# A change to a kernel

A Trainium2 kernel in Tile for eight cores. Each change is traced through the code before it is run; then its result is given, and at the end why.

## The inputs

From the reference program:

~~~python
kernel_name = 'mk_vit_tower_d1_tok_img1024_r4_df9e49'
~~~

The reference program's inputs, by name, type and shape, before any split over the cores:

~~~text
x: bfloat16 [64, 3, 224, 224]
L0_tok_W: bfloat16 [256, 768]
L0_tok_b: bfloat16 [256]
L0_attn_log_A: bfloat16 [256]
L0_attn_W_B: bfloat16 [256, 256]
L0_attn_b_B: bfloat16 [256]
L0_attn_W_C: bfloat16 [256, 256]
L0_attn_b_C: bfloat16 [256]
L0_attn_W_D: bfloat16 [256, 256]
L0_attn_b_D: bfloat16 [256]
L0_attn_log_dt: bfloat16 [1]
L0_ffn_in_proj_w: bfloat16 [768, 256]
L0_ffn_in_proj_b: bfloat16 [768]
L0_ffn_out_proj_w: bfloat16 [256, 256]
L0_ffn_out_proj_b: bfloat16 [256]
L0_ffn_ln1_g: bfloat16 [256]
L0_ffn_ln1_b: bfloat16 [256]
L0_ffn_ln2_g: bfloat16 [256]
L0_ffn_ln2_b: bfloat16 [256]
L0_ffn_wg: bfloat16 [256, 8]
L0_ffn_w1: bfloat16 [8, 256, 1024]
L0_ffn_b1: bfloat16 [8, 1024]
L0_ffn_w2: bfloat16 [8, 1024, 256]
L0_ffn_b2: bfloat16 [8, 256]
~~~

## The kernel

This version passes the check below. Parts that the changes do not touch are left out, as marked.

~~~python
import numpy as np
import concourse.bass as bass
import concourse.tile as tile
from concourse import mybir
from concourse.libnrt import ArmIdentity, PhysicalAddress, get_dma_mask_from_physical
from concourse.kernels.custom_comms.mesh import (
    tile_mesh_allgather_device,
    tile_mesh_alltoall_device,
)
F32, F16, BF = mybir.dt.float32, mybir.dt.float16, mybir.dt.bfloat16
AF, ALU, AX = mybir.ActivationFunctionType, mybir.AluOpType, mybir.AxisListType
G8 = [list(range(8))]
CAP, NT, NC, NP, NQ = 1568, 196, 26, 13, 208
EPS = 1e-5
GROUPS = [(0, 2), (2, 5), (5, 9), (9, 13)]
FIN = [(0, 2), (2, 5), (5, 7), (7, 9), (9, 11), (11, 13)]
def input_shard_spec():
    ax = ("core_a", "core_b", "hbm")
    return {
        "x": (ax, None, None, None),
        "L0_ffn_w1": (ax, None, None),
        "L0_ffn_b1": (ax, None),
        "L0_ffn_w2": (ax, None, None),
        "L0_ffn_b2": (ax, None),
    }
def _consts():
    k = np.arange(128)[:, None]
    m = np.arange(128)[None, :]
    ident = k == m
# ... lines 30 to 34 left out
    e01 = (k < 2) & (m >= 0)
    f16 = np.concatenate([ident, row, first, tri, dup, blk, e01, e01, e01, e01], 1).astype(np.float16)
    tab = np.zeros((8, 32), np.float32)
    for c in range(8):
        tab[c, 0:13] = [1.0 if 26 * c + 2 * t < NT else 0.0 for t in range(13)]
        tab[c, 16:24] = [1.0 if cc < c else 0.0 for cc in range(8)]
    return f16, tab
def kernel(tc, ins, outs):
    nc = tc.nc
    V, S, P, T, Q = nc.vector, nc.scalar, nc.gpsimd, nc.tensor, nc.sync
    ins = {k: v[:] for k, v in ins.items()}
    out = outs[0][:]
    big_np, tab_np = _consts()
    big_d = nc.inline_tensor(big_np, name="cst_big")
    tab_d = nc.inline_tensor(tab_np, name="cst_tab")
    hsnd = nc.dram_tensor("hsnd", [8, 8, NC, 256], BF)
    hrcv = nc.dram_tensor("hrcv", [8, 8, NC, 256], BF)
    gdr = nc.dram_tensor("gdr", [4, 32, 128], F16)
    pid = nc.sync.partition_id()
    with tc.sbuf_pool(name="const", bufs=1) as cp:
        A = tc.tile_pool(name="pa", bufs=1)
        ap_ = A.__enter__()
        big = cp.tile([128, 1280], F16, name="big")
        Q.dma_start(out=big[:, 0:128], in_=big_d[:, 0:128])
        x = ins["x"]
        xt = [ap_.tile([126, 3584], BF, name=f"X{t}") for t in range(3)]
        def load_x(t):
            n = 3 if t < 2 else 2
            xsrc = x[3 * t:3 * t + n].rearrange("i c (gh pr) w -> (i c gh) (pr w)", pr=16)
            for h in range(2):
                Q.dma_start(out=xt[t][0:n * 42, h * 1792:(h + 1) * 1792], in_=xsrc[:, h * 1792:(h + 1) * 1792])
        def load_rows(name, key, rows, pool=cp):
            t = pool.tile([128, rows // 128, ins[key].shape[-1]], BF, name=name)
            Q.dma_start(out=t[:], in_=ins[key].rearrange("(h p) k -> p h k", p=128))
            return t
        br = cp.tile([128, 4, 256], BF, name="br")
        P.memset(br[:], 0.0)
        def brow(slot, r, key):
            Q.dma_start(out=br[r:r + 1, slot, :], in_=ins[key].unsqueeze(0))
        def col(name, key, n):
            t = cp.tile([128, n // 128], BF, name=name)
            src = ins[key]
            src = src if src.ndim == 1 else src[0]
            Q.dma_start(out=t[:], in_=src.rearrange("(h p) -> p h", p=128))
            return t
        def bcast(name, key, n):
            t = cp.tile([128, n], BF, name=name)
            Q.dma_start(out=t[:], in_=ins[key].unsqueeze(0).partition_broadcast(128))
            return t
        Wsb = load_rows("Wsb", "L0_tok_W", 256, ap_)
        load_x(0)
        brow(0, 0, "L0_tok_b")
        Q.dma_start(out=big[:, 128:1280], in_=big_d[:, 128:1280])
        load_x(1)
        WB = load_rows("WB", "L0_attn_W_B", 256, ap_)
        WD = load_rows("WD", "L0_attn_W_D", 256, ap_)
        WC = load_rows("WC", "L0_attn_W_C", 256, ap_)
        brow(1, 0, "L0_attn_b_B")
        brow(2, 0, "L0_attn_b_C")
        brow(2, 1, "L0_attn_b_D")
        ldt = bcast("ldt", "L0_attn_log_dt", 1)
        lAc = col("lAc", "L0_attn_log_A", 256)
        load_x(2)
        WI = load_rows("WI", "L0_ffn_in_proj_w", 768, ap_)
        WO = load_rows("WO", "L0_ffn_out_proj_w", 256, ap_)
        WG = load_rows("WG", "L0_ffn_wg", 256)
        w1 = ap_.tile([128, 2, 1024], BF, name="w1")
        Q.dma_start(out=w1[:], in_=ins["L0_ffn_w1"][0].rearrange("(h p) k -> p h k", p=128))
        w2 = ap_.tile([128, 8, 256], BF, name="w2")
        Q.dma_start(out=w2[:], in_=ins["L0_ffn_w2"][0].rearrange("(h p) k -> p h k", p=128))
        inb = col("inb", "L0_ffn_in_proj_b", 768)
        g1c = col("g1c", "L0_ffn_ln1_g", 256)
        b1nc = col("b1nc", "L0_ffn_ln1_b", 256)
        brow(3, 0, "L0_ffn_out_proj_b")
        eb1 = col("eb1", "L0_ffn_b1", 1024)
        eb2 = col("eb2", "L0_ffn_b2", 256)
        g1b = bcast("g1b", "L0_ffn_ln1_g", 256)
        b1b = bcast("b1b", "L0_ffn_ln1_b", 256)
        g2b = bcast("g2b", "L0_ffn_ln2_g", 256)
        b2b = bcast("b2b", "L0_ffn_ln2_b", 256)
        tab = cp.tile([128, 32], F32, name="tab")
        Q.dma_start(out=tab[:], in_=tab_d[bass.ds(pid, 1), :].partition_broadcast(128))
        ident = big[:, 0:128]
        mrow = big[:, 128:256]
        mfirst = big[:, 256:384]
        mtri = big[:, 384:512]
        mdup = big[:, 512:640]
        e01 = big[:, 768:1280]
        identb = cp.tile([128, 128], BF, name="identb")
        V.tensor_copy(out=identb[:], in_=ident)
        nidentb = cp.tile([128, 128], BF, name="nidentb")
        V.tensor_scalar(nidentb[:], ident, -1.0, None, op0=ALU.mult)
        mh = cp.tile([128, 4], F32, name="mh")
        V.memset(mh[:], -0.5)
        def ln_scalars(pool, mv, n, w, tag, std=None):
            r = pool.tile([128, 3, 4], F32, tag=tag, name=tag)
            V.tensor_scalar(r[:n, 2, 0:w], mv[:, :, 1], EPS, None, op0=ALU.add)
            P.tensor_tensor(out=r[:n, 0, 0:w], in0=r[:n, 2, 0:w], in1=mh[:n, 0:w], op=ALU.pow)
            V.scalar_tensor_tensor(r[:n, 1, 0:w], mv[:, :, 0], -1.0, r[:n, 0, 0:w], op0=ALU.mult, op1=ALU.mult)
            if std is not None:
                V.tensor_tensor(out=std, in0=r[:n, 2, 0:w], in1=r[:n, 0, 0:w], op=ALU.mult)
            return r
        Vb = cp.tile([128, NC, 2, 128], F16, name="Vb")
        P.memset(Vb[:], 0.0)
        oh = cp.tile([128, 16, 8], F16, name="oh")
        pref = cp.tile([128, 8], F32, name="pref")
# ... lines 141 to 143 left out
        for g in range(4):
            gt = cp.tile([128, 16, 8], F16, name=f"gmp{g}")
            P.memset(gt[:], 0.0)
            gmp.append(gt)
        zr = cp.tile([128, 64, 2, NC], F16, name="zr")
        hh = cp.tile([128, NP, 256], BF, name="hh")
        W12 = cp.tile([128, 8, 514], F16, name="W12")
        WIT = cp.tile([128, 2, 768], BF, name="WIT")
        WOT = cp.tile([128, 2, 256], BF, name="WOT")
        wgs = cp.tile([128, 2, 8], F16, name="wgs")
        wgb = cp.tile([128, 8], F32, name="wgb")
        B12 = cp.tile([128, 4, 256], F16, name="B12")
        OBR = cp.tile([128, 256], F16, name="OBR")
        QT = cp.tile([128, 2, NP * 128], F16, name="QT")
        KT = cp.tile([128, 2, NP * 128], F16, name="KT")
        inb32 = cp.tile([128, 6], F32, name="inb32")
        g1c32 = cp.tile([128, 2], F32, name="g1c32")
        with tc.psum_pool(name="psa", bufs=3) as ps, tc.tile_pool(name="wk", bufs=3) as wp:
            def tp(dt=BF):
                return ps.tile([128, 1024], dt, tag="tp", name="tp")
            def mm():
                return ps.tile([128, 512], F32, tag="mm", name="mm", bufs=5)
            WT = ap_.tile([128, 3, 2, 256], BF, name="WT")
            XT = ap_.tile([128, 2, 4768], BF, name="XT")
            V.memset(XT[:, :, 4704:4768], 0.0)
            for q, js in ((0, (0, 1)), (1, (2,))):
                t = tp()
                for a, j in enumerate(js):
                    for h in range(2):
                        for e in range(2):
                            o = ((a * 2 + h) * 2 + e) * 128
                            T.transpose(t[:, o:o + 128], Wsb[:, e, j * 256 + h * 128:j * 256 + h * 128 + 128], identb[:])
                S.copy(out=WT[:, js[0]:js[-1] + 1].rearrange("p j h e -> p (j h e)"), in_=t[:, 0:len(js) * 512])
            XR = []
            for t in range(3):
                n = 126 if t < 2 else 84
                xr = ap_.tile([126, 2, 14, 128], BF, name=f"XR{t}")
                for h in range(2):
                    V.tensor_copy(out=xr[:n, h].rearrange("p g (r c) -> p g r c", r=8),
                                  in_=xt[t][:n, h * 1792:(h + 1) * 1792].rearrange("p (r g c) -> p g r c", r=8, g=14))
                XR.append(xr)
            def patches(t, h):
                n = 126 if t < 2 else 84
                for b in range(2):
                    pt = tp()
                    for w in range(7):
                        T.transpose(pt[:, w * n:(w + 1) * n], XR[t][:n, h, b * 7 + w, :], identb[:n, :n])
                    dst = XT[:, h, t * 1764:t * 1764 + n * 14].rearrange("p (a g) -> p a g", g=14)[:, :, b * 7:b * 7 + 7]
                    (V.tensor_copy if b and t == 0 else S.copy)(out=dst, in_=pt[:, 0:7 * n].rearrange("p (g a) -> p a g", g=7))
            def transposed(dst, src, ro, scale=None):
                for k in range(2):
                    pt = tp()
                    for r in range(ro):
                        T.transpose(pt[:, r * 128:(r + 1) * 128], src[:, r, k * 128:(k + 1) * 128], identb[:])
                    if scale is not None:
                        V.tensor_scalar(dst[:, k, :], pt[:, :ro * 128], scale, None, op0=ALU.mult)
                    else:
                        S.copy(out=dst[:, k, :], in_=pt[:, :ro * 128])
            WBT = ap_.tile([128, 2, 256], BF, name="WBT")
            WDT = ap_.tile([128, 2, 256], BF, name="WDT")
            WCT = ap_.tile([128, 2, 256], F16, name="WCT")
            coef = ap_.tile([128, 2, 2 * NQ], F32, name="coef")
            dt = cp.tile([128, 1], F32, name="dt")
            Ab = cp.tile([128, 2], F32, name="Ab")
            def ssm_weights():
                S.activation(out=dt[:], in_=ldt[:], func=AF.Exp)
                S.activation(out=Ab[:], in_=lAc[:], func=AF.Exp)
                V.tensor_scalar(Ab[:], Ab[:], dt[:], None, op0=ALU.mult)
                S.activation(out=Ab[:], in_=Ab[:], func=AF.Exp, scale=-1.0)
                P.memset(coef[:], 0.0)
                for h in range(2):
                    for i in range(2):
                        c = coef[:, h, i * NQ + 1:(i + 1) * NQ]
                        V.tensor_scalar(c, c, Ab[:, h:h + 1], None, op0=ALU.add)
                transposed(WBT, WB, 2)
                transposed(WDT, WD, 2)
                transposed(WCT, WC, 2, dt[:])
            u = ap_.tile([104, 8, 2, 256], F16, name="u")
            st1 = ap_.tile([104, 8, 2, 2], F32, name="st1")
            std1 = ap_.tile([104, 8, 2], F32, name="std1")
            dstd = ap_.tile([104, 8, 2, 104], F16, name="dstd")
            uT = ap_.tile([128, 2, 8, NQ], F16, name="uT")
            xs = ap_.tile([128, 2, 8, NQ], F16, name="xs")
            zsend = ap_.tile([128, 8, 8, 2, NC], F16, name="zsend")
            hs = ap_.tile([104, 8, 2, 256], BF, name="hs")
            def stats(dst_mv, src, n):
                b6 = wp.tile([128, 6], F32, tag="b6", name="b6", bufs=4)
                V.bn_stats(out=b6[:n, :], in_=src)
                V.bn_aggr(out=dst_mv, in_=b6[:n, :])
            def embed_a(img):
                m = mm()
                for hf in range(2):
                    o = m[:104, hf * 256:(hf + 1) * 256]
                    T.matmul(o, lhsT=e01[:, 0:104], rhs=br[:, 0, :], start=True, stop=False)
                    for k in range(6):
                        j, h = k % 3, k // 3
                        c0 = img * 588 + hf * 312 + j
                        T.matmul(o, lhsT=XT[:, h, c0:c0 + 310:3], rhs=WT[:, j, h, :], start=False, stop=(k == 5))
                for hf in range(2):
                    o = m[:104, hf * 256:(hf + 1) * 256]
                    stats(st1[:, img, hf, :], o, 104)
                r = ln_scalars(wp, st1[:, img], 104, 2, "ra", std1[:, img, :])
                for hf in range(2):
                    S.activation(out=u[:, img, hf, :], in_=m[:104, hf * 256:(hf + 1) * 256], func=AF.Identity, scale=r[:104, 0, hf:hf + 1], bias=r[:104, 1, hf:hf + 1])
                for hf in range(2):
                    P.tensor_scalar(dstd[:, img, hf, :], ident[:104, :104], std1[:, img, hf:hf + 1], None, op0=ALU.mult)
            def embed_b(img):
                t = tp(F16)
                for k in range(2):
                    for hf in range(2):
                        T.transpose(t[:, k * NQ + hf * 104:k * NQ + hf * 104 + 104], u[:, img, hf, k * 128:(k + 1) * 128], ident[:104, :104])
                V.tensor_copy(out=uT[:, :, img, :], in_=t[:, 0:2 * NQ].rearrange("p (k n) -> p k n", k=2))
            def scan(b):
                for h in range(2):
                    m = mm()
                    T.matmul(m[:, 0:2 * NQ], lhsT=br[:, 1, h * 128:(h + 1) * 128], rhs=e01[:, 0:2 * NQ], start=True, stop=False)
                    for k in range(2):
                        T.matmul(m[:, 0:2 * NQ], lhsT=WBT[:, k, h * 128:(h + 1) * 128], rhs=uT[:, k, 2 * b:2 * b + 2, :].rearrange("p a n -> p (a n)"), start=False, stop=(k == 1))
                    V.tensor_tensor_scan(out=xs[:, h, 2 * b:2 * b + 2, :].rearrange("p a n -> p (a n)"), data0=coef[:, h, :], data1=m[:, 0:2 * NQ], initial=0.0, op0=ALU.mult, op1=ALU.add)
            ZS = {}
            def out_a(img):
                m = mm()
                mv = wp.tile([104, 2, 2], F32, tag="mv", name="mv")
                for hf in range(2):
                    o = m[:104, hf * 256:(hf + 1) * 256]
                    n0 = hf * 104
                    T.matmul(o, lhsT=e01[:, 0:104], rhs=br[:, 2, :], start=True, stop=False)
                    T.matmul(o, lhsT=dstd[:, img, hf, :], rhs=u[:, img, hf, :], start=False, stop=False)
                    for k in range(2):
                        T.matmul(o, lhsT=uT[:, k, img, n0:n0 + 104], rhs=WDT[:, k, :], start=False, stop=False)
                    for k in range(2):
                        T.matmul(o, lhsT=xs[:, k, img, n0:n0 + 104], rhs=WCT[:, k, :], start=False, stop=(k == 1))
                for hf in range(2):
                    stats(mv[:, hf, :], m[:104, hf * 256:(hf + 1) * 256], 104)
                r = ln_scalars(wp, mv[:], 104, 2, "ra")
                zs = wp.tile([104, 2, 256], F16, tag="zs", name="zs")
                for hf in range(2):
                    S.activation(out=zs[:, hf, :], in_=m[:104, hf * 256:(hf + 1) * 256], func=AF.Identity, scale=r[:104, 0, hf:hf + 1], bias=r[:104, 1, hf:hf + 1])
                for hf in range(2):
                    S.activation(out=hs[:, img, hf, :], in_=m[:104, hf * 256:(hf + 1) * 256], func=AF.Identity, bias=st1[:, img, hf, 0:1])
                    Q.dma_start(out=hsnd[4 * hf:4 * hf + 4, img], in_=hs[:, img, hf, :])
                ZS[img] = zs
            def out_b(img):
                zs = ZS[img]
                tt = tp(F16)
                for k in range(2):
                    for hf in range(2):
                        T.transpose(tt[:, k * NQ + hf * 104:k * NQ + hf * 104 + 104], zs[:, hf, k * 128:(k + 1) * 128], ident[:104, :104])
                V.tensor_copy(out=zsend[:, :, img].rearrange("p c k n -> p k c n"), in_=tt[:, 0:2 * NQ].rearrange("p (k c n) -> p k c n", k=2, c=8))
            w12m = cp.tile([128, 514], F16, name="w12m")
            w1T = ap_.tile([128, 8, 256], BF, name="w1T")
            def merged_a():
                for q in range(2):
                    t = tp()
                    for k in range(2):
                        for f in range(4):
                            T.transpose(t[:, f * 256 + k * 128:f * 256 + k * 128 + 128], w1[:, k, (q * 4 + f) * 128:(q * 4 + f + 1) * 128], identb[:])
                    S.copy(out=w1T[:, q * 4:q * 4 + 4, :].rearrange("p f d -> p (f d)"), in_=t[:])
            def merged_b():
                for k in range(2):
                    m = mm()
                    for f in range(8):
                        T.matmul(m[:, 0:256], lhsT=w1T[:, f, k * 128:(k + 1) * 128], rhs=w2[:, f, :], start=(f == 0), stop=(f == 7))
                    V.tensor_scalar(w12m[:, k * 256:(k + 1) * 256], m[:, 0:256], g1c32[:, k:k + 1], None, op0=ALU.mult)
                hb = mm()
                for f in range(8):
                    for k in range(2):
                        T.matmul(hb[:, f:f + 1], lhsT=w1[:, k, f * 128:(f + 1) * 128], rhs=b1nc[:, k:k + 1], start=(k == 0), stop=(k == 1))
                hbT = ap_.tile([128, 8], BF, name="hbT")
                V.tensor_tensor(out=hbT[:], in0=hb[:, 0:8], in1=eb1[:], op=ALU.add)
                for d in range(2):
                    for f in range(8):
                        T.matmul(hb[:, 16 + d:17 + d], lhsT=w2[:, f, d * 128:(d + 1) * 128], rhs=hbT[:, f:f + 1], start=(f == 0), stop=(f == 7))
                V.tensor_tensor(out=w12m[:, 512:514], in0=hb[:, 16:18], in1=eb2[:], op=ALU.add)
            def attention_weights():
                V.tensor_copy(out=inb32[:], in_=inb[:])
                V.tensor_copy(out=g1c32[:], in_=g1c[:])
                m = mm()
                T.matmul(m[:, 0:256], lhsT=e01[:, 0:128], rhs=br[:, 3, :], start=True, stop=False)
                for k in range(2):
                    T.matmul(m[:, 0:256], lhsT=inb[:, 4 + k:5 + k].to_broadcast([128, 128]), rhs=WOT[:, k, :], start=False, stop=(k == 1))
                S.copy(out=OBR[:], in_=m[:, 0:256])
                for k in range(2):
                    V.tensor_scalar(wgs[:, k, :], WG[:, k, :], g1c32[:, k:k + 1], None, op0=ALU.mult)
                m = mm()
                for k in range(2):
                    T.matmul(m[:, 0:8], lhsT=b1nc[:, k:k + 1].to_broadcast([128, 128]), rhs=WG[:, k, :], start=(k == 0), stop=(k == 1))
                V.tensor_copy(out=wgb[:], in_=m[:, 0:8])
            with tc.manual_schedule(engines={mybir.EngineType.PE}):
                patches(0, 0)
                patches(0, 1)
                for n in range(8):
                    embed_a(n)
                    if n == 0:
                        ssm_weights()
                    if n < 2:
                        patches(1, n)
                    elif 3 <= n < 5:
                        patches(2, n - 3)
                    if n >= 1:
                        embed_b(n - 1)
                    if n >= 5:
                        out_b(n - 5)
                    if n >= 3:
                        out_a(n - 3)
                    if n == 5:
                        transposed(WOT, WO, 2)
                    if n >= 2 and n % 2 == 0:
                        scan(n // 2 - 1)
                out_a(5)
                embed_b(7)
                out_b(3)
                scan(3)
                transposed(WIT, WI, 6)
                out_b(4)
                attention_weights()
                out_a(6)
                out_a(7)
                out_b(5)
                merged_a()
                out_b(6)
                out_b(7)
                merged_b()
            tile_mesh_alltoall_device(tc, zr[:].rearrange("p (r l) k n -> p r (l k n)", r=8), zsend[:].rearrange("p c l k n -> p c (l k n)"), replica_groups=G8)
            tile_mesh_allgather_device(tc, W12[:], w12m[:], "R p f -> S p R f", replica_groups=G8)
            hin, hout = hsnd[:].rearrange("s l n d -> s (l n d)"), hrcv[:].rearrange("s l n d -> s (l n d)")
            tile_mesh_alltoall_device(tc, hout, hin, "R S F -> S R F", replica_groups=G8)
            for n2 in range(2):
                Q.dma_start(out=hh[n2 * 64:n2 * 64 + 64], in_=hrcv[:].rearrange("r l (t two) d -> two (r l) t d", two=2)[n2])
        A.__exit__(None, None, None)
        with tc.tile_pool(name="pc", bufs=1) as cc, tc.tile_pool(name="wc", bufs=2) as wc, tc.psum_pool(name="psc", bufs=2) as ps:
            def tp16():
                return ps.tile([128, 1024], F16, tag="tp", name="tp16")
            def mm():
                return ps.tile([128, 512], F32, tag="mm", name="mm", bufs=4)
            z1T = cc.tile([128, NP, 2, 128], F16, name="z1T")
            y1 = cc.tile([128, NP, 256], F16, name="y1")
            moe = cc.tile([128, NP, 256], F16, name="moe")
            b12t = cc.tile([128, 2, 4, 128], F16, name="b12t")
            P.memset(b12t[:], 0.0)
            def bias_columns():
                for d in range(2):
                    for t in range(4):
                        P.tensor_copy(out=b12t[:, d, t, t * 8:t * 8 + 8], in_=W12[:, :, 512 + d])
            def bias_rows():
                bt = tp16()
                for t in range(4):
                    for d in range(2):
                        T.transpose(bt[:, t * 256 + d * 128:t * 256 + d * 128 + 128], b12t[:, d, t, :], ident)
                S.copy(out=B12[:].rearrange("p t d -> p (t d)"), in_=bt[:])
            def inputs(g):
                a, b = GROUPS[g]
                np_ = b - a
                W = np_ * 128
                cols = slice(a * 128, b * 128)
                zv = zr[:].rearrange("p l k n -> p k n l")
                for dst, f0, eng in ((QT, 0, 0), (KT, 2, 1)):
                    for f in range(2):
                        m = mm()
                        for k in range(2):
                            T.matmul(m[:, 0:W], lhsT=WIT[:, k, (f0 + f) * 128:(f0 + f + 1) * 128], rhs=zv[:, k, 2 * a:2 * b], start=(k == 0), stop=(k == 1))
# ... lines 405 to 416 left out
            def scores(g):
                a, b = GROUPS[g]
                np_ = b - a
                W = np_ * 128
                sc = ps.tile([128, 2, 512], F32, tag="sc", name="sc", bufs=1)
# ... lines 422 to 428 left out
                mx = wc.tile([128, 2, 8], F32, tag="mx", name="mx")
                sv = sc[:, :, 0:W].rearrange("p h (a m) -> p h a m", m=64)
                V.tensor_reduce(out=mx[:, :, 0:2 * np_], in_=sv, axis=AX.X, op=ALU.max)
                sub = wc.tile([128, 2, 512], F32, tag="sub", name="sub", bufs=1)
                V.tensor_tensor(out=sub[:, :, 0:W].rearrange("p h (a m) -> p h a m", m=64), in0=sv, in1=mx[:, :, 0:2 * np_].unsqueeze(3).to_broadcast([128, 2, 2 * np_, 64]), op=ALU.subtract)
                ex = wc.tile([128, 8, 2, 64], F16, tag="ex", name="ex")
                S.activation(out=ex[:, 0:2 * np_].rearrange("p a h m -> p h a m"), in_=sub[:, :, 0:W].rearrange("p h (a m) -> p h a m", m=64), func=AF.Exp, scale=0.125)
                return ex
            def normalise(g, ex):
                np_ = GROUPS[g][1] - GROUPS[g][0]
                sm = wc.tile([128, 8, 2], F32, tag="sm", name="sm")
                V.tensor_reduce(out=sm[:, 0:2 * np_], in_=ex[:, 0:2 * np_], axis=AX.X, op=ALU.add)
                rs = wc.tile([128, 8, 2], F16, tag="rs", name="rs")
                with nc.allow_low_precision(reason="the weights it scales are float16"):
                    V.reciprocal(out=rs[:, 0:2 * np_], in_=sm[:, 0:2 * np_])
                V.tensor_tensor(out=ex[:, 0:2 * np_], in0=ex[:, 0:2 * np_], in1=rs[:, 0:2 * np_].unsqueeze(3).to_broadcast([128, 2 * np_, 2, 64]), op=ALU.mult)
            def values(g, ex):
                a, b = GROUPS[g]
                np_ = b - a
                W = np_ * 128
# ... lines 449 to 451 left out
                PT = wc.tile([128, 4, 2, 128], F16, tag="PT", name="PT")
                S.copy(out=PT[:, 0:np_].rearrange("p t a l -> p (t a l)"), in_=pt[:, 0:np_ * 256])
                OT = wc.tile([128, 2, 512], F16, tag="OT", name="OT")
# ... lines 455 to 461 left out
            def project_a(g, OT):
# ... lines 463 to 465 left out
                for t0 in range(0, np_, 2):
                    tn = min(2, np_ - t0)
                    ao = mm()
                    mv = wc.tile([128, 2, 2], F32, tag="mv", name="mvc", bufs=3)
# ... lines 470 to 477 left out
                    for t in range(t0, t0 + tn):
                        b6 = wc.tile([128, 6], F32, tag="b6", name="b6c", bufs=4)
                        V.bn_stats(out=b6[:], in_=ao[:, (t - t0) * 256:(t - t0) * 256 + 256])
                        V.bn_aggr(out=mv[:, t - t0, :], in_=b6[:])
                    r = wc.tile([128, 3, 4], F32, tag="rc", name="rc", bufs=3)
# ... lines 483 to 486 left out
            def project_c(g, parts):
                zs1 = []
                for t0, tn, ao, mv, r in parts:
                    V.scalar_tensor_tensor(r[:, 1, 0:tn], mv[:, 0:tn, 0], -1.0, r[:, 0, 0:tn], op0=ALU.mult, op1=ALU.mult)
                    for t in range(t0, t0 + tn):
                        z1 = wc.tile([128, 256], F16, tag="z1", name="z1", bufs=8)
                        S.activation(out=z1[:], in_=ao[:, (t - t0) * 256:(t - t0) * 256 + 256], func=AF.Identity, scale=r[:, 0, t - t0:t - t0 + 1], bias=r[:, 1, t - t0:t - t0 + 1])
                        zs1.append(z1)
                return zs1
            def project_b(g, zs1):
                a, b = GROUPS[g]
                np_ = b - a
                for t0 in range(0, np_, 2):
                    tn = min(2, np_ - t0)
                    pz = tp16()
                    for t in range(t0, t0 + tn):
                        for k in range(2):
                            T.transpose(pz[:, (t - t0) * 256 + k * 128:(t - t0) * 256 + k * 128 + 128], zs1[t][:, k * 128:(k + 1) * 128], ident)
                    V.tensor_copy(out=z1T[:, a + t0:a + t0 + tn].rearrange("p t k n -> p (t k n)"), in_=pz[:, 0:tn * 256])
            def residual(g, zs1, which=None):
                a, b = GROUPS[g]
                for t in which or range(b - a):
                    P.tensor_tensor(out=y1[:, a + t, :], in0=zs1[t][:], in1=g1b[:], op=ALU.mult)
                    P.tensor_tensor(out=y1[:, a + t, :], in0=y1[:, a + t, :], in1=b1b[:], op=ALU.add)
            def gating(g):
# ... lines 512 to 517 left out
                lgs = wc.tile([128, 4, 8], F32, tag="lgs", name="lgs")[:, 0:np_]
                V.tensor_tensor(out=lgs, in0=m[:, 0:np_ * 8].rearrange("p (t e) -> p t e", e=8), in1=wgb[:].unsqueeze(1).to_broadcast([128, np_, 8]), op=ALU.add)
                gm = wc.tile([128, 4], F32, tag="gm", name="gm")[:, 0:np_]
# ... lines 521 to 523 left out
                eq = wc.tile([128, 4, 8], F32, tag="eq", name="eq")[:, 0:np_]
                V.scalar_tensor_tensor(eq, lgs, 0.0, pref[:].unsqueeze(1).to_broadcast([128, np_, 8]), op0=ALU.is_ge, op1=ALU.mult)
                S.activation(out=lgs, in_=lgs, func=AF.Exp)
                gate = wc.tile([128, 4], F32, tag="gate", name="gate")[:, 0:np_]
# ... lines 528 to 533 left out
            def spread(g):
                np_ = GROUPS[g][1] - GROUPS[g][0]
                gt = tp16()
                T.transpose(gt[:, 0:128], gmp[g][:].rearrange("p t e -> p (t e)"), ident)
                gT = wc.tile([128, 128], F16, tag="gT", name="gT")
                S.copy(out=gT[:], in_=gt[:, 0:128])
                Q.dma_start(out=gdr[g, 0:np_ * 8], in_=gT[0:np_ * 8, :])
                gb = wc.tile([128, 4, 8, 128], F16, tag="gb", name="gb")
                Q.dma_start(out=gb[:, 0:np_].rearrange("p t e n -> p (t e n)"), in_=gdr[g:g + 1, 0:np_ * 8].rearrange("o a n -> o (a n)").partition_broadcast(128))
                return gT, gb
            def dispatch(g, t, eng):
                gb = G[g][1]
                a = GROUPS[g][0]
                xg = wc.tile([128, 8, 2, 128], F16, tag="xg", name="xg", bufs=4)
                eng.tensor_tensor(out=xg[:].rearrange("p e k n -> p k e n"), in0=z1T[:, a + t].unsqueeze(2).to_broadcast([128, 2, 8, 128]),
                                  in1=gb[:, t].unsqueeze(1).to_broadcast([128, 2, 8, 128]), op=ALU.mult)
                X[g, t] = xg
# ... lines 551 to 565 left out
            call = cc.tile([128, 8, 8], F16, name="call")
            def counts():
                m = mm()
                for t in range(NP):
                    T.matmul(m[:, 0:8], lhsT=mrow, rhs=oh[:, t, :], start=(t == 0), stop=(t == NP - 1))
                S.activation(out=warm[:], in_=gmp[3][:, 0, 0:1], func=AF.Sqrt)
                cnt = cc.tile([128, 8], F16, name="cnt")
                V.tensor_copy(out=cnt[:], in_=m[:, 0:8])
                tile_mesh_allgather_device(tc, call[:], cnt[:], "R p f -> S p R f", replica_groups=G8)
            def keeps():
# ... lines 576 to 580 left out
                ccm = cc.tile([128, 8, 8], F16, name="ccm")
# ... lines 582 to 586 left out
                kq = cc.tile([128, NP, 8], F32, name="kq")
                V.scalar_tensor_tensor(kq[:], lv, float(CAP), oh[:, 0:NP], op0=ALU.is_lt, op1=ALU.mult)
                kp = cc.tile([128, NP], F32, name="kp")
                V.tensor_reduce(out=kp[:], in_=kq[:], axis=AX.X, op=ALU.add)
                return kp
            every = cc.tile([128, 8, NP, 256], BF, name="every")
            ob = cc.tile([128, NP, 256], BF, name="ob")
            epst = cc.tile([128, 1], F32, name="epst")
            warm = cc.tile([128, 1], F32, name="warm")
# ... lines 596 to 601 left out
            def clear(g):
                a, b = GROUPS[g]
                for c in range(0, 8, 2):
                    P.memset(every[:, c:c + 2, a:b, :].bitcast(F32), 0.0)
            def skip(g):
                a, b = GROUPS[g]
                P.tensor_tensor(out=hh[:, a:b, :], in0=hh[:, a:b, :], in1=b2b[:].unsqueeze(1).to_broadcast([128, b - a, 256]), op=ALU.add)
            def mask(a, b):
                for t in range(a, b):
                    if t in late:
                        S.activation(out=moe[:, t, :], in_=moe[:, t, :], func=AF.Identity, scale=KP[0][:, t:t + 1])
            def final_a(a, b):
                np_ = b - a
                mv = wc.tile([128, 4, 2], F32, tag="mvd", name="mvd", bufs=3)
                v = wc.tile([128, 3, 256], F16, tag="v", name="v", bufs=3)
                for t in range(a, b):
                    V.tensor_tensor(out=v[:, t - a, :], in0=moe[:, t, :], in1=y1[:, t, :], op=ALU.add)
                return a, b, v, mv
            def final_t(a, b, v, mv):
                np_ = b - a
                b6 = wc.tile([128, 4, 6], F32, tag="b6d", name="b6d")
                for t in range(np_):
                    V.bn_stats(out=b6[:, t, :], in_=v[:, t, :])
                for t in range(np_):
                    V.bn_aggr(out=mv[:, t, :], in_=b6[:, t, :])
            def final_q(a, b, v, mv):
                np_ = b - a
                r = wc.tile([128, 4], F32, tag="rd", name="rd", bufs=3)
                S.activation(out=r[:, 0:np_], in_=mv[:, 0:np_, 1], func=AF.Sqrt, bias=epst[:])
                return a, b, v, mv, r
            def final_b(a, b, v, mv, r):
                np_ = b - a
                V.reciprocal(out=r[:, 0:np_], in_=r[:, 0:np_])
                y = wc.tile([128, 3, 256], BF, tag="y", name="y")
                for t in range(np_):
                    V.tensor_scalar(y[:, t, :], v[:, t, :], mv[:, t, 0:1], r[:, t:t + 1], op0=ALU.subtract, op1=ALU.mult)
                V.tensor_tensor(out=y[:, 0:np_], in0=y[:, 0:np_], in1=g2b[:].unsqueeze(1).to_broadcast([128, np_, 256]), op=ALU.mult)
                V.tensor_tensor(out=ob[:, a:b, :], in0=y[:, 0:np_], in1=hh[:, a:b, :], op=ALU.add)
            def send(gather, q, a, b):
                for arm in tc.SwitchCoreId([mybir.EngineType.Pool]):
                    rank = arm.logical % 8
                    dst = phys_of[arm.node_id_4, arm.logical - rank]
                    pa = PhysicalAddress.from_phys(dst, node_id=arm.node_id_4)
                    mask = get_dma_mask_from_physical(int(arm) % 128, dst)
                    gather.remote_dma(every[:, rank, a:b, :], ob[:, a:b, :], remote_sem=gather.sems[q], pid=pa.pnc, routing_id=pa.rid, dma_engine_mask=mask)
                    if rank == 0:
                        total = 0
                        for r in range(8):
                            total += get_dma_mask_from_physical(phys_of[arm.node_id_4, arm.logical + r], dst).bit_count()
                        gather.wait_inc(gather.sems[q], total, acquire=[every[:, :, a:b, :]])
            def store(a, b):
                for t in range(a, b):
                    C = 8 if t < 7 else 7
                    for n2 in range(2):
                        Q.dma_start(out=ov[n2, :, t:t + 13 * C - 12:13], in_=every[n2 * 64:n2 * 64 + 64, 0:C, t, :])
# ... lines 657 to 778 left out
~~~

## The check

Each version is built for the chip and then run in the instruction-level simulator with its race detector on. The run must end, and the outputs must be finite and agree with the reference within bounds. A version can fail by a data race, a semaphore race, a deadlock, NaN or inf, wrong values, a read of memory that it has not written, or a refusal by the build. The simulator fills memory that was never written with NaN and refuses most reads of bytes that still belong to an earlier tile. Tile gives a tile its slot at its first write; tiles of one tag take their slots in the order in which the code first writes them, while other ready work may be reordered; a deadlock over slots is found when the kernel is built. The race detector takes semaphore waits and drains, with what follows from them, as order. Queue order serves between TensorE's matmuls and transposes, except in the row-tile case below; on another engine it does not order a compute instruction's write after an earlier compute instruction's read, whatever the distance. It also counts as data races, when nothing orders them, two engines on one PSUM bank and 32-partition quadrant, reads included; two matmuls from different row tiles of one tiling mode into one bank and quadrant; and two Pool instructions in which different Q7 cores both read or both write the same 16 partitions, the cores being counted from each operand's start partition. A wait on an engine's compute instruction covers its earlier compute instructions. Most reads of SBUF or PSUM bytes last written under another tensor's name are refused, padding included.

## Change 1, to the kernel above

~~~diff
--- before.py
+++ after.py
@@ -71,16 +71,18 @@
         P.memset(br[:], 0.0)
         def brow(slot, r, key):
             Q.dma_start(out=br[r:r + 1, slot, :], in_=ins[key].unsqueeze(0))
-        def col(name, key, n):
+        def col(name, key, n, eng=Q):
             t = cp.tile([128, n // 128], BF, name=name)
             src = ins[key]
             src = src if src.ndim == 1 else src[0]
-            Q.dma_start(out=t[:], in_=src.rearrange("(h p) -> p h", p=128))
+            eng.dma_start(out=t[:], in_=src.rearrange("(h p) -> p h", p=128))
             return t
-        def bcast(name, key, n):
+        def bcast(name, key, n, eng=Q):
             t = cp.tile([128, n], BF, name=name)
-            Q.dma_start(out=t[:], in_=ins[key].unsqueeze(0).partition_broadcast(128))
+            eng.dma_start(out=t[:], in_=ins[key].unsqueeze(0).partition_broadcast(128))
             return t
+        ldt = bcast("ldt", "L0_attn_log_dt", 1, S)
+        lAc = col("lAc", "L0_attn_log_A", 256, S)
         Wsb = load_rows("Wsb", "L0_tok_W", 256, ap_)
         load_x(0)
         brow(0, 0, "L0_tok_b")
@@ -90,11 +92,10 @@
         WD = load_rows("WD", "L0_attn_W_D", 256, ap_)
         WC = load_rows("WC", "L0_attn_W_C", 256, ap_)
         brow(1, 0, "L0_attn_b_B")
-        brow(2, 0, "L0_attn_b_C")
-        brow(2, 1, "L0_attn_b_D")
-        ldt = bcast("ldt", "L0_attn_log_dt", 1)
-        lAc = col("lAc", "L0_attn_log_A", 256)
         load_x(2)
+        u = ap_.tile([114, 7, 2, 256], F16, name="u")
+        for r, key in ((112, "L0_attn_b_C"), (113, "L0_attn_b_D")):
+            P.dma_start(out=u[r:r + 1].rearrange("p j h e -> p (j h) e"), in_=ins[key].unsqueeze(0).unsqueeze(0).to_broadcast([1, 14, 256]))
         WI = load_rows("WI", "L0_ffn_in_proj_w", 768, ap_)
         WO = load_rows("WO", "L0_ffn_out_proj_w", 256, ap_)
         WG = load_rows("WG", "L0_ffn_wg", 256)
@@ -164,8 +165,7 @@
             def mm():
                 return ps.tile([128, 512], F32, tag="mm", name="mm", bufs=5)
             WT = ap_.tile([128, 3, 2, 256], BF, name="WT")
-            XT = ap_.tile([128, 2, 4768], BF, name="XT")
-            V.memset(XT[:, :, 4704:4768], 0.0)
+            XT = ap_.tile([128, 2, 4704], BF, name="XT")
             for q, js in ((0, (0, 1)), (1, (2,))):
                 t = tp()
                 for a, j in enumerate(js):
@@ -202,7 +202,7 @@
             WBT = ap_.tile([128, 2, 256], BF, name="WBT")
             WDT = ap_.tile([128, 2, 256], BF, name="WDT")
             WCT = ap_.tile([128, 2, 256], F16, name="WCT")
-            coef = ap_.tile([128, 2, 2 * NQ], F32, name="coef")
+            coef = ap_.tile([128, 2, 616], F32, name="coef")
             dt = cp.tile([128, 1], F32, name="dt")
             Ab = cp.tile([128, 2], F32, name="Ab")
             def ssm_weights():
@@ -212,84 +212,106 @@
                 S.activation(out=Ab[:], in_=Ab[:], func=AF.Exp, scale=-1.0)
                 P.memset(coef[:], 0.0)
                 for h in range(2):
-                    for i in range(2):
-                        c = coef[:, h, i * NQ + 1:(i + 1) * NQ]
-                        V.tensor_scalar(c, c, Ab[:, h:h + 1], None, op0=ALU.add)
+                    for i in range(0, 616, NT):
+                        c = coef[:, h, i + 1:min(i + NT, 616)]
+                        P.tensor_scalar(c, c, Ab[:, h:h + 1], None, op0=ALU.add)
                 transposed(WBT, WB, 2)
                 transposed(WDT, WD, 2)
                 transposed(WCT, WC, 2, dt[:])
-            u = ap_.tile([104, 8, 2, 256], F16, name="u")
-            st1 = ap_.tile([104, 8, 2, 2], F32, name="st1")
-            std1 = ap_.tile([104, 8, 2], F32, name="std1")
-            dstd = ap_.tile([104, 8, 2, 104], F16, name="dstd")
-            uT = ap_.tile([128, 2, 8, NQ], F16, name="uT")
-            xs = ap_.tile([128, 2, 8, NQ], F16, name="xs")
+            st1 = ap_.tile([112, 7, 2, 2], F32, name="st1")
+            std1 = ap_.tile([112, 7, 2], F32, name="std1")
+            dstd = ap_.tile([114, 7, 2, 112], F16, name="dstd")
+            P.memset(dstd[96:114], 1.0)
+            uT = ap_.tile([128, 2, 1568], F16, name="uT")
+            xs = ap_.tile([128, 2, 1568], F16, name="xs")
             zsend = ap_.tile([128, 8, 8, 2, NC], F16, name="zsend")
-            hs = ap_.tile([104, 8, 2, 256], BF, name="hs")
+            P.memset(zsend[:, 7, :, :, 14:NC], 0.0)
+            hs = ap_.tile([112, 7, 2, 256], BF, name="hs")
+            Q.dma_start(out=hsnd[7, :, 14:NC, :].rearrange("i n d -> i (n d)"), in_=Vb[0:8].bitcast(BF).rearrange("p n a d -> p (n a d)")[:, 0:12 * 256])
+            def pieces(t0, t1):
+                res = []
+                while t0 < t1:
+                    i, r = divmod(t0, NT)
+                    c, n = divmod(r, NC)
+                    m = min(t1, (i + 1) * NT) - t0
+                    if n == 0 and m >= NC:
+                        k = m // NC
+                        res.append((i, c, k, 0, NC, t0))
+                        t0 += k * NC
+                    else:
+                        k = min(m, NC - n)
+                        res.append((i, c, 1, n, k, t0))
+                        t0 += k
+                return res
             def stats(dst_mv, src, n):
                 b6 = wp.tile([128, 6], F32, tag="b6", name="b6", bufs=4)
                 V.bn_stats(out=b6[:n, :], in_=src)
                 V.bn_aggr(out=dst_mv, in_=b6[:n, :])
-            def embed_a(img):
+            def embed_a(j):
                 m = mm()
                 for hf in range(2):
-                    o = m[:104, hf * 256:(hf + 1) * 256]
-                    T.matmul(o, lhsT=e01[:, 0:104], rhs=br[:, 0, :], start=True, stop=False)
+                    o = m[:112, hf * 256:(hf + 1) * 256]
+                    T.matmul(o, lhsT=e01[:, 0:112], rhs=br[:, 0, :], start=True, stop=False)
                     for k in range(6):
-                        j, h = k % 3, k // 3
-                        c0 = img * 588 + hf * 312 + j
-                        T.matmul(o, lhsT=XT[:, h, c0:c0 + 310:3], rhs=WT[:, j, h, :], start=False, stop=(k == 5))
+                        jj, h = k % 3, k // 3
+                        c0 = j * 672 + hf * 336 + jj
+                        T.matmul(o, lhsT=XT[:, h, c0:c0 + 334:3], rhs=WT[:, jj, h, :], start=False, stop=(k == 5))
                 for hf in range(2):
-                    o = m[:104, hf * 256:(hf + 1) * 256]
-                    stats(st1[:, img, hf, :], o, 104)
-                r = ln_scalars(wp, st1[:, img], 104, 2, "ra", std1[:, img, :])
+                    stats(st1[:, j, hf, :], m[:112, hf * 256:(hf + 1) * 256], 112)
+                r = ln_scalars(wp, st1[:, j], 112, 2, "ra", std1[:, j, :])
                 for hf in range(2):
-                    S.activation(out=u[:, img, hf, :], in_=m[:104, hf * 256:(hf + 1) * 256], func=AF.Identity, scale=r[:104, 0, hf:hf + 1], bias=r[:104, 1, hf:hf + 1])
+                    S.activation(out=u[:112, j, hf, :], in_=m[:112, hf * 256:(hf + 1) * 256], func=AF.Identity, scale=r[:112, 0, hf:hf + 1], bias=r[:112, 1, hf:hf + 1])
                 for hf in range(2):
-                    P.tensor_scalar(dstd[:, img, hf, :], ident[:104, :104], std1[:, img, hf:hf + 1], None, op0=ALU.mult)
-            def embed_b(img):
+                    P.tensor_scalar(dstd[:112, j, hf, :], ident[:112, :112], std1[:, j, hf:hf + 1], None, op0=ALU.mult)
+            def embed_b(j):
                 t = tp(F16)
                 for k in range(2):
                     for hf in range(2):
-                        T.transpose(t[:, k * NQ + hf * 104:k * NQ + hf * 104 + 104], u[:, img, hf, k * 128:(k + 1) * 128], ident[:104, :104])
-                V.tensor_copy(out=uT[:, :, img, :], in_=t[:, 0:2 * NQ].rearrange("p (k n) -> p k n", k=2))
+                        T.transpose(t[:, k * 224 + hf * 112:k * 224 + hf * 112 + 112], u[:112, j, hf, k * 128:(k + 1) * 128], ident[:112, :112])
+                V.tensor_copy(out=uT[:, :, j * 224:(j + 1) * 224], in_=t[:, 0:448].rearrange("p (k n) -> p k n", k=2))
             def scan(b):
+                c0 = b * 448
+                w = min(448, 1568 - c0)
                 for h in range(2):
                     m = mm()
-                    T.matmul(m[:, 0:2 * NQ], lhsT=br[:, 1, h * 128:(h + 1) * 128], rhs=e01[:, 0:2 * NQ], start=True, stop=False)
+                    T.matmul(m[:, 0:w], lhsT=br[:, 1, h * 128:(h + 1) * 128], rhs=e01[:, 0:w], start=True, stop=False)
                     for k in range(2):
-                        T.matmul(m[:, 0:2 * NQ], lhsT=WBT[:, k, h * 128:(h + 1) * 128], rhs=uT[:, k, 2 * b:2 * b + 2, :].rearrange("p a n -> p (a n)"), start=False, stop=(k == 1))
-                    V.tensor_tensor_scan(out=xs[:, h, 2 * b:2 * b + 2, :].rearrange("p a n -> p (a n)"), data0=coef[:, h, :], data1=m[:, 0:2 * NQ], initial=0.0, op0=ALU.mult, op1=ALU.add)
+                        T.matmul(m[:, 0:w], lhsT=WBT[:, k, h * 128:(h + 1) * 128], rhs=uT[:, k, c0:c0 + w], start=False, stop=(k == 1))
+                    o = c0 % NT
+                    V.tensor_tensor_scan(out=xs[:, h, c0:c0 + w], data0=coef[:, h, o:o + w], data1=m[:, 0:w], initial=xs[:, h, c0 - 1:c0] if b else 0.0, op0=ALU.mult, op1=ALU.add)
             ZS = {}
-            def out_a(img):
+            def out_a(j):
                 m = mm()
-                mv = wp.tile([104, 2, 2], F32, tag="mv", name="mv")
+                mv = wp.tile([112, 2, 2], F32, tag="mv", name="mv")
                 for hf in range(2):
-                    o = m[:104, hf * 256:(hf + 1) * 256]
-                    n0 = hf * 104
-                    T.matmul(o, lhsT=e01[:, 0:104], rhs=br[:, 2, :], start=True, stop=False)
-                    T.matmul(o, lhsT=dstd[:, img, hf, :], rhs=u[:, img, hf, :], start=False, stop=False)
+                    o = m[:112, hf * 256:(hf + 1) * 256]
+                    n0 = j * 224 + hf * 112
+                    T.matmul(o, lhsT=dstd[:, j, hf, :], rhs=u[:, j, hf, :], start=True, stop=False)
                     for k in range(2):
-                        T.matmul(o, lhsT=uT[:, k, img, n0:n0 + 104], rhs=WDT[:, k, :], start=False, stop=False)
+                        T.matmul(o, lhsT=uT[:, k, n0:n0 + 112], rhs=WDT[:, k, :], start=False, stop=False)
                     for k in range(2):
-                        T.matmul(o, lhsT=xs[:, k, img, n0:n0 + 104], rhs=WCT[:, k, :], start=False, stop=(k == 1))
+                        T.matmul(o, lhsT=xs[:, k, n0:n0 + 112], rhs=WCT[:, k, :], start=False, stop=(k == 1))
                 for hf in range(2):
-                    stats(mv[:, hf, :], m[:104, hf * 256:(hf + 1) * 256], 104)
-                r = ln_scalars(wp, mv[:], 104, 2, "ra")
-                zs = wp.tile([104, 2, 256], F16, tag="zs", name="zs")
+                    stats(mv[:, hf, :], m[:112, hf * 256:(hf + 1) * 256], 112)
+                r = ln_scalars(wp, mv[:], 112, 2, "ra")
+                zs = wp.tile([112, 2, 256], F16, tag="zs", name="zs")
                 for hf in range(2):
-                    S.activation(out=zs[:, hf, :], in_=m[:104, hf * 256:(hf + 1) * 256], func=AF.Identity, scale=r[:104, 0, hf:hf + 1], bias=r[:104, 1, hf:hf + 1])
+                    S.activation(out=zs[:, hf, :], in_=m[:112, hf * 256:(hf + 1) * 256], func=AF.Identity, scale=r[:112, 0, hf:hf + 1], bias=r[:112, 1, hf:hf + 1])
                 for hf in range(2):
-                    S.activation(out=hs[:, img, hf, :], in_=m[:104, hf * 256:(hf + 1) * 256], func=AF.Identity, bias=st1[:, img, hf, 0:1])
-                    Q.dma_start(out=hsnd[4 * hf:4 * hf + 4, img], in_=hs[:, img, hf, :])
-                ZS[img] = zs
-            def out_b(img):
-                zs = ZS[img]
+                    S.activation(out=hs[:, j, hf, :], in_=m[:112, hf * 256:(hf + 1) * 256], func=AF.Identity, bias=st1[:, j, hf, 0:1])
+                    n0 = j * 224 + hf * 112
+                    for i, c, k, n, w, t in pieces(n0, n0 + 112):
+                        Q.dma_start(out=hsnd[c:c + k, i, n:n + w], in_=hs[t - n0:t - n0 + k * w, j, hf, :])
+                ZS[j] = zs
+            def out_b(j):
+                zs = ZS[j]
                 tt = tp(F16)
                 for k in range(2):
                     for hf in range(2):
-                        T.transpose(tt[:, k * NQ + hf * 104:k * NQ + hf * 104 + 104], zs[:, hf, k * 128:(k + 1) * 128], ident[:104, :104])
-                V.tensor_copy(out=zsend[:, :, img].rearrange("p c k n -> p k c n"), in_=tt[:, 0:2 * NQ].rearrange("p (k c n) -> p k c n", k=2, c=8))
+                        T.transpose(tt[:, k * 224 + hf * 112:k * 224 + hf * 112 + 112], zs[:, hf, k * 128:(k + 1) * 128], ident[:112, :112])
+                tv = tt[:, 0:448].rearrange("p (k n) -> p k n", k=2)
+                for i, c, k, n, w, t in pieces(j * 224, (j + 1) * 224):
+                    V.tensor_copy(out=zsend[:, c:c + k, i, :, n:n + w].rearrange("p c k n -> p k c n"), in_=tv[:, :, t - j * 224:t - j * 224 + k * w].rearrange("p k (c n) -> p k c n", c=k))
             w12m = cp.tile([128, 514], F16, name="w12m")
             w1T = ap_.tile([128, 8, 256], BF, name="w1T")
             def merged_a():
@@ -299,25 +321,28 @@
                         for f in range(4):
                             T.transpose(t[:, f * 256 + k * 128:f * 256 + k * 128 + 128], w1[:, k, (q * 4 + f) * 128:(q * 4 + f + 1) * 128], identb[:])
                     S.copy(out=w1T[:, q * 4:q * 4 + 4, :].rearrange("p f d -> p (f d)"), in_=t[:])
-            def merged_b():
-                for k in range(2):
-                    m = mm()
+            def merged_b(part):
+                if part == 0:
+                    V.tensor_copy(out=g1c32[:], in_=g1c[:])
+                k = part
+                m = mm()
+                for f in range(8):
+                    T.matmul(m[:, 0:256], lhsT=w1T[:, f, k * 128:(k + 1) * 128], rhs=w2[:, f, :], start=(f == 0), stop=(f == 7))
+                V.tensor_scalar(w12m[:, k * 256:(k + 1) * 256], m[:, 0:256], g1c32[:, k:k + 1], None, op0=ALU.mult)
+                hb = mm()
+                if part == 0:
                     for f in range(8):
-                        T.matmul(m[:, 0:256], lhsT=w1T[:, f, k * 128:(k + 1) * 128], rhs=w2[:, f, :], start=(f == 0), stop=(f == 7))
-                    V.tensor_scalar(w12m[:, k * 256:(k + 1) * 256], m[:, 0:256], g1c32[:, k:k + 1], None, op0=ALU.mult)
-                hb = mm()
-                for f in range(8):
-                    for k in range(2):
-                        T.matmul(hb[:, f:f + 1], lhsT=w1[:, k, f * 128:(f + 1) * 128], rhs=b1nc[:, k:k + 1], start=(k == 0), stop=(k == 1))
-                hbT = ap_.tile([128, 8], BF, name="hbT")
-                V.tensor_tensor(out=hbT[:], in0=hb[:, 0:8], in1=eb1[:], op=ALU.add)
-                for d in range(2):
-                    for f in range(8):
-                        T.matmul(hb[:, 16 + d:17 + d], lhsT=w2[:, f, d * 128:(d + 1) * 128], rhs=hbT[:, f:f + 1], start=(f == 0), stop=(f == 7))
-                V.tensor_tensor(out=w12m[:, 512:514], in0=hb[:, 16:18], in1=eb2[:], op=ALU.add)
+                        for k in range(2):
+                            T.matmul(hb[:, f:f + 1], lhsT=w1[:, k, f * 128:(f + 1) * 128], rhs=b1nc[:, k:k + 1], start=(k == 0), stop=(k == 1))
+                    V.tensor_tensor(out=hbT[:], in0=hb[:, 0:8], in1=eb1[:], op=ALU.add)
+                else:
+                    for d in range(2):
+                        for f in range(8):
+                            T.matmul(hb[:, 16 + d:17 + d], lhsT=w2[:, f, d * 128:(d + 1) * 128], rhs=hbT[:, f:f + 1], start=(f == 0), stop=(f == 7))
+                    V.tensor_tensor(out=w12m[:, 512:514], in0=hb[:, 16:18], in1=eb2[:], op=ALU.add)
+            hbT = ap_.tile([128, 8], BF, name="hbT")
             def attention_weights():
                 V.tensor_copy(out=inb32[:], in_=inb[:])
-                V.tensor_copy(out=g1c32[:], in_=g1c[:])
                 m = mm()
                 T.matmul(m[:, 0:256], lhsT=e01[:, 0:128], rhs=br[:, 3, :], start=True, stop=False)
                 for k in range(2):
@@ -332,38 +357,49 @@
             with tc.manual_schedule(engines={mybir.EngineType.PE}):
                 patches(0, 0)
                 patches(0, 1)
-                for n in range(8):
-                    embed_a(n)
-                    if n == 0:
-                        ssm_weights()
-                    if n < 2:
-                        patches(1, n)
-                    elif 3 <= n < 5:
-                        patches(2, n - 3)
-                    if n >= 1:
-                        embed_b(n - 1)
-                    if n >= 5:
-                        out_b(n - 5)
-                    if n >= 3:
-                        out_a(n - 3)
-                    if n == 5:
-                        transposed(WOT, WO, 2)
-                    if n >= 2 and n % 2 == 0:
-                        scan(n // 2 - 1)
+                embed_a(0)
+                ssm_weights()
+                embed_a(1)
+                patches(1, 0)
+                embed_b(0)
+                patches(1, 1)
+                embed_b(1)
+                scan(0)
+                embed_a(2)
+                patches(2, 0)
+                out_a(0)
+                embed_a(3)
+                patches(2, 1)
+                embed_b(2)
+                out_a(1)
+                embed_b(3)
+                scan(1)
+                embed_a(4)
+                out_b(0)
+                out_a(2)
+                embed_a(5)
+                out_b(1)
+                embed_b(4)
+                out_a(3)
+                embed_b(5)
+                scan(2)
+                embed_a(6)
+                out_b(2)
+                out_a(4)
+                transposed(WOT, WO, 2)
+                merged_a()
+                embed_b(6)
+                scan(3)
+                out_b(3)
                 out_a(5)
-                embed_b(7)
-                out_b(3)
-                scan(3)
                 transposed(WIT, WI, 6)
+                out_a(6)
                 out_b(4)
+                merged_b(0)
                 attention_weights()
-                out_a(6)
-                out_a(7)
                 out_b(5)
-                merged_a()
                 out_b(6)
-                out_b(7)
-                merged_b()
+                merged_b(1)
             tile_mesh_alltoall_device(tc, zr[:].rearrange("p (r l) k n -> p r (l k n)", r=8), zsend[:].rearrange("p c l k n -> p c (l k n)"), replica_groups=G8)
             tile_mesh_allgather_device(tc, W12[:], w12m[:], "R p f -> S p R f", replica_groups=G8)
             hin, hout = hsnd[:].rearrange("s l n d -> s (l n d)"), hrcv[:].rearrange("s l n d -> s (l n d)")
~~~

### Trace

1. Hunks in order.
   - `col`/`bcast` gain `eng`; `ldt` and `lAc` go first, on the ACT queue.
   - Slot 2 of `br` is no longer loaded. `u` becomes [114,7,2,256]; two Pool DMAs fill rows 112 and 113.
   - `XT` shrinks to 4704 columns and its tail memset goes.
   - `coef` is 616 wide and is filled on Pool.
   - `st1`, `std1`, `dstd`, `uT`, `xs` and `hs` become seven tiles of 2x112 tokens. `dstd` rows 96-113 are set to 1.0.
   - Core 7's padding in `zsend` and `hsnd` is zeroed explicitly; `pieces` is new.
   - `embed_*`, `scan` and `out_*` are re-indexed; `scan` carries a state.
   - `merged_b` is split in two, `hbT` is hoisted, the `g1c32` copy moves, and the PE order is rewritten.

2. Early loads. `ldt` and `lAc` are still `cp` tiles, each written by one DMA and read in `ssm_weights`. ACT may issue plain DMAs. Nothing else changes for them.

3. Bias rows. Each destination `u[r:r+1]` viewed as [1,14,256] takes a [1,14,256] broadcast source. The source is bf16 and `u` is float16, so this DMA casts. The Trainium skill allows a cast only on a DMA issued from GpSimd, and `P.dma_start` is that. The destination names each element once. ACT later writes only `u[:112]`, so the rows are disjoint.

4. Does the product still add both biases? `dstd[:, j, hf, :]` is 114x112. Rows 0-111 hold diag(std) and rows 112-113 hold ones. Times `u`, this gives std*u + b_C + b_D. The removed e01 matmul gave the same two rows. The diagonal matmul is now first with `start=True`, M=112, covering every row that the later ones add to. The hf=1 group opens in the same bank only after hf=0 has issued its last matmul, so clearing bits there harms no open sum.

5. Pool overlap on `dstd`. `P.memset(dstd[96:114], 1.0)` counts cores from partition 96, so core 0 writes 96-111. `P.tensor_scalar(dstd[:112, ...])` counts from 0, so core 6 writes 96-111. Are two different cores writing the same 16 partitions without order? Pool program order alone would not settle it. The second instruction reads `std1`, written on VectorE by `V.tensor_tensor(out=std, ...)`, which needs `r[:n, 0]` from Pool's `pow`. The memset has no input and is written before every `embed_a`, while the first `pow` depends on the x loads, transposes, matmuls and statistics. With the memset ahead of that `pow` on the queue, VectorE's wait on `pow` covers the memset, and Pool's wait on VectorE carries it to the diagonal write. Tile also sees the overlapping writes. The order comes from the path through `std1`.

6. `XT` bounds. Columns run i*588 + 3*token + jj, so global token T begins at 3T. First trip: c0=0, indices 0..333 in steps of 3, 112 of them. Middle, j=3 hf=1 jj=2: c0=2354. Last, j=6 hf=1 jj=2: c0=4370, slice end 4704, exactly the width, last index 4703. `patches` writes 1764+1764+1176=4704 columns, so no tail is missing. Timing: j=2 needs 1344-2015, after both `patches(1,*)`; j=5 needs 3360-4031, after both `patches(2,*)`. All columns are written before their readers.

7. `coef`. Fill ranges are 1..195, 197..391, 393..587 and 589..615, leaving zeros at 0, 196, 392 and 588. Scan offsets are 0, 448%196=56, 896%196=112 and 1344%196=168, with ends 448, 504, 560 and 392, all within 616. A zero appears where (c0+t)%196 is 0, which is an image start. The memset and in-place adds on Pool share start partition 0, so the same cores serve the same partitions.

8. Scan carry. For b=1, `initial=xs[:, h, 447:448]` was the last output of scan 0. It is a float16 [128,1] operand; the Trainium skill says the Vector engine reads such a scalar at its own dtype. A same-engine read-after-write there is not safe by queue order alone, but Tile tracks the `xs` overlap and supplies the wait. Rounding the state to float16 three times is small. Widths are 448, 448, 448 and 224, under 512 fp32 and within `e01`'s 512 columns. `embed_b(2b)` and `embed_b(2b+1)` precede each scan; `embed_b(6)` precedes the last.

9. `pieces(112,224)`: (0,4,1,8,18,112), (0,5,2,0,26,130), (0,7,1,0,14,182), (1,0,1,0,26,196), (1,1,1,0,2,222). The counts are 18+52+14+26+2=112. The last range ends at 1568, image 7 core 7, n 0..13. The DMA pairs [k,w,256] with [k*w,256], the kind of pairing the old [4,26,256] from [104,256] had; element counts and order match. Source partitions start anywhere, which DMA permits. In `out_b`, both sides are [128,2,k,w].

10. Padding. Only c=7, n 14..25 is left by `pieces`. `zsend[:, 7, :, :, 14:NC]` is memset, disjoint from the copies. `hsnd[7, :, 14:NC]` takes [8,3072] zeros from `Vb`, memset earlier under the same name; its later writers in left-out lines come after this read by Tile's tracking. Does zero padding yield NaN? Those positions formerly held other finite values; `tab` marks them 0. `scores`, `gating` and `project_a` are partly left out, so only finiteness of zero inputs is visible, and `ln_scalars` and its like add EPS.

11. PSUM and slots. `tp` 3 + `mm` 5 = 8 banks, unchanged. `zs` has 3 buffers: `out_a(3)` follows `out_b(0)`, `out_a(4)` follows `out_b(1)`, `out_a(5)` follows `out_b(2)`, `out_a(6)` follows `out_b(3)`. Every `mm` tile is released by ACT or VectorE work that needs no later PE instruction. No slot cycle appears.

12. `out_a` inputs: tiles 0-1 after scan 0, 2-3 after scan 1, 4 after scan 2, 5-6 after scan 3. The PE order respects this.

13. `merged_b`. `merged_a` writes `w1T` first. Part 0 fills `g1c32` before `attention_weights` reads it. `hbT` is created before any call, written in part 0 and read in part 1. Part 1 takes a fresh `hb` and writes columns 16 and 17 before the read. `w12m` columns 0-255, 256-511 and 512-513 are all written before the allgather.

14. Space: `coef` adds 1600 bytes a partition, while `u`, `hs`, `uT`, `xs`, `dstd` and `XT` lose more. Transpose outputs start at multiples of 224 bytes, with even counts.

15. No fault followed from the printed lines. The riskiest new access is the pair of Pool writes to `dstd` partitions 96-111, closed by the `std1` path in `ln_scalars`. What remains is the float16 `initial` and the unseen padding masks. Forecast: it should pass.

Verdict before the run: it passes the check (chance of passing: 80 in 100).

### Result

The version passed the check.

## Why change 1 passed

A near version produced NaN or inf:

~~~text
concourse.bass_interp.WorkerFailure: Worker process crashed during simulation: 1 (exit code 1), 3 (exit code 1), 4 (exit code 1), 5 (exit code 1), 6 (exit code 1), 8 (exit code 1)
Worker 1 raised bass_rust.NonfiniteError: hsnd has 24576 nan elements, 46.15384615384615%
(The other workers' errors are in this exception's `raised`, and on stderr.)
~~~

From that version to this one:

~~~diff
--- before.py
+++ after.py
@@ -228,4 +228,5 @@
             P.memset(zsend[:, 7, :, :, 14:NC], 0.0)
             hs = ap_.tile([112, 7, 2, 256], BF, name="hs")
+            Q.dma_start(out=hsnd[7, :, 14:NC, :].rearrange("i n d -> i (n d)"), in_=Vb[0:8].bitcast(BF).rearrange("p n a d -> p (n a d)")[:, 0:12 * 256])
             def pieces(t0, t1):
                 res = []
~~~

The easiest place to break was core 7's padding in the DRAM buffer `hsnd`. With 196 tokens an image and `NC` = 26, core 7 gets 196 − 7·26 = 14 tokens, so `pieces` never yields c=7 with n 14..25. Yet `hin` is `hsnd[:]` whole, and `tile_mesh_alltoall_device(tc, hout, hin, ...)` sends every row.

The near version lacks one line, the `Q.dma_start(out=hsnd[7, :, 14:NC, :]...)` that copies zeros from `Vb`. Its message counts 24576 NaN: 8·12·256 = 24576, exactly that slice. 46.15% of 8·26·256 = 53248, so the read that tripped is likely the part addressed to core 7. The rule is the check's: memory never written is NaN.

The line holds because `Vb` is memset by Pool before, under the same name, and `Vb[0:8]` gives eight partitions, one an image, each 6656 two-byte elements, of which 12·256 = 3072 are taken.

Before the change no fill was needed: `hsnd[4 * hf:4 * hf + 4, img]` took 104 = 4·26 computed rows for each half, filling all 26 positions of every core with finite values. The twin buffer `zsend` is kept right by `P.memset(zsend[:, 7, :, :, 14:NC], 0.0)`.

On a chip. No chip run of this version is shown, and a pass in the simulator leaves that open.

The trace in hindsight. Step 10 decided it: it found that only core 7's n 14..25 is left by `pieces` and named both fills, though step 15 ranks the `dstd` overlap as riskier. Step 12, read as what each tile needs, asks too much of tile 5: scan 2 writes columns 896..1343, which hold tile 5's 1120..1343, so only tile 6 needs scan 3. The PE order runs `scan(3)` before `out_a(5)` anyway, so nothing follows from it. Step 10 rested partly on left-out lines, for the padding masks and for later writers of `Vb`; step 11's slots rest on the printed order. The pass settles, for the simulator, the float16 `initial` and zero padding doubts, and the order of the two Pool writes to `dstd` partitions 96-111.

To carry over. When a change stops computing padding rows but a whole-buffer exchange still sends them, subtract the written ranges from the buffer's shape and find, for every buffer sent, the line that fills the rest.
